# A change to a kernel

A Trainium2 kernel in Tile for eight cores. Each change is traced through the code before it is run; then its result is given, and at the end why.

## The inputs

From the reference program:

~~~python
kernel_name = 'mk_adj_preln_d1_adj_512_c73bf2'
_drawn_inputs = setup_float32
def setup_float32(seed: int = 0):
    np.random.seed(seed)
    _w = jnp.asarray
    def _rec_inputs():
        import jax
        import jax.numpy as jnp
        _gk = jax.random.key(0)
        x = -0.0002928 + 1 * jax.random.normal(jax.random.fold_in(_gk, 1), (16, 1024, 512), jnp.float32)
        _w = (1.0 + jnp.arange(1024, dtype=jnp.float32)) ** -0.5
        _w = _w / _w.mean()
        _pij = jnp.clip(0.0078125 * _w[:, None] * _w[None, :], 0.0, 1.0)
        _a = jax.random.uniform(jax.random.fold_in(_gk, 2), (1024, 1024)) < _pij
        _a = jnp.logical_or(_a, jnp.eye(1024, dtype=bool))
        _af = _a.astype(jnp.float32)
        adj = _af
        return x, adj
    x, adj = _rec_inputs()
    def _L0_gnn_setup():
        import jax, jax.numpy as jnp
        import numpy as np
        B, N, D = (4, 2048, 512)
        H, HD = (8, 64)
        key = jax.random.key(0)
        ks = jax.random.split(key, 6)
        x = jax.random.normal(ks[0], (B, N, D), dtype=jnp.float32)
        adj = (jax.random.uniform(ks[1], (N, N)) < 0.1).astype(jnp.float32)
        adj = jnp.maximum(adj, jnp.eye(N, dtype=jnp.float32))
        s = 0.02
        Wq = jax.random.normal(ks[2], (D, H * HD), dtype=jnp.float32) * s
        Wk = jax.random.normal(ks[3], (D, H * HD), dtype=jnp.float32) * s
        Wv = jax.random.normal(ks[4], (D, H * HD), dtype=jnp.float32) * s
        bq = jnp.zeros((H * HD,), dtype=jnp.float32)
        bk = jnp.zeros((H * HD,), dtype=jnp.float32)
        bv = jnp.zeros((H * HD,), dtype=jnp.float32)
        return {'x': x, 'adj': adj, 'Wq': Wq, 'bq': bq, 'Wk': Wk, 'bk': bk, 'Wv': Wv, 'bv': bv}
    _L0_gnn_all = _L0_gnn_setup()
    _L0_gnn_in = {k: v for k, v in _L0_gnn_all.items() if k in ('Wq', 'bq', 'Wk', 'bk', 'Wv', 'bv', )}
    del _L0_gnn_all
    return {
        "x": x,
        "adj": adj,
        "L0_gnn_Wq": _L0_gnn_in["Wq"],
        "L0_gnn_bq": _L0_gnn_in["bq"],
        "L0_gnn_Wk": _L0_gnn_in["Wk"],
        "L0_gnn_bk": _L0_gnn_in["bk"],
        "L0_gnn_Wv": _L0_gnn_in["Wv"],
        "L0_gnn_bv": _L0_gnn_in["bv"],
    }
def setup_float32(seed=0):
    import zlib
    import numpy as np
    out = dict(_drawn_inputs(seed))
    spreads = {'L0_gnn_bq': (0.0, 0.8), 'L0_gnn_bk': (0.0, 0.8), 'L0_gnn_bv': (0.0, 0.1)}
    factors = {'L0_gnn_Wq': 7.476, 'L0_gnn_Wk': 6.99}
    for name, (base, spread) in spreads.items():
        noise = np.random.default_rng([zlib.crc32(name.encode()), seed]).standard_normal(out[name].shape)
        drawn = base * np.exp(spread * noise) if base else spread * noise
        out[name] = jnp.asarray(drawn.astype(out[name].dtype))
    for name, factor in factors.items():
        out[name] = (out[name] * factor).astype(out[name].dtype)
    return out
def setup_inputs():
    return {k: jnp.asarray(v).astype(jnp.bfloat16) for k, v in setup_float32(0).items()}
~~~

## The kernel

This version passes the check below.

~~~python
import concourse.bass as bass
import concourse.tile as tile
from concourse import mybir
from concourse.masks import make_identity
from concourse.libnrt import PhysicalAddress, get_dma_mask_from_physical, logical_to_physical_core_id
ACT = mybir.ActivationFunctionType
ALU = mybir.AluOpType
BF = mybir.dt.bfloat16
F32 = mybir.dt.float32
ET = mybir.EngineType
def input_shard_spec():
    return {}
def kernel(tc, ins, outs):
    nc = tc.nc
    units = [(0, hp, qh * 512, 512) for hp in range(4) for qh in range(2)]
    units += [(1, hp, qh * 512, 512) for hh in ((0, 1), (2, 3)) for qh in range(2) for hp in hh][:6]
    units += [(1, hp, q0, 256) for q0 in (512, 768) for hp in (2, 3)]
    steps = [(u, i) for u, unit in enumerate(units) for i in range(unit[3] // 128)]
    first_step = [steps.index((u, 0)) for u in range(len(units))]
    pieces = [
        (0, range(0, 8), 0, 256),
        (0, range(0, 8), 256, 256),
        (1, range(0, 4), 0, 256),
        (1, range(4, 8), 0, 256),
        (1, range(0, 4), 256, 256),
        (1, range(4, 6), 256, 256),
        (1, range(6, 8), 256, 256),
    ]
    place = []
    for b, hp, q0, qn in units:
        for c, (pb, ts, c0, cn) in enumerate(pieces):
            if pb == b and q0 // 128 in ts and c0 <= hp * 128 < c0 + cn:
                r0 = q0 // 128 - ts[0]
                place.append((c, slice(r0, r0 + qn // 128), slice(hp * 128 - c0, hp * 128 - c0 + 128)))
    opens = {[p[0] for p in place].index(c) for c in range(len(pieces))}
    closes = {len(place) - 1 - [p[0] for p in place][::-1].index(c) for c in range(len(pieces))}
    with tc.sbuf_pool(name="flags", bufs=1) as fp:
        flags = fp.tile([128, 8], F32, name="flags")
        need = fp.tile([1, 1], mybir.dt.int32, name="need")
        fast_path(tc, ins, outs, units, steps, first_step, pieces, place, opens, closes, flags, need)
        bad = nc.values_load(need[0:1, 0:1], min_val=0, max_val=1)
        with tc.If(bad != 0):
            exact_path(tc, ins, outs)
def fast_path(tc, ins, outs, units, steps, first_step, pieces, place, opens, closes, flags, need):
    nc = tc.nc
    x, adj = ins["x"], ins["adj"]
    wq, wk, wv = ins["L0_gnn_Wq"], ins["L0_gnn_Wk"], ins["L0_gnn_Wv"]
    bq, bk, bv = ins["L0_gnn_bq"], ins["L0_gnn_bk"], ins["L0_gnn_bv"]
    out = outs[0]
    G, npieces = len(steps), len(pieces)
    with (
        tc.sbuf_pool(name="const", bufs=1) as cp,
        tc.sbuf_pool(name="work", bufs=1) as wp,
        tc.psum_pool(name="ps", bufs=1) as pp,
    ):
        lands = [
            nc.dram_tensor(f"land{c}", [8, 128, len(ts) * cn], BF, kind="Internal")[:]
            for c, (_, ts, _, cn) in enumerate(pieces)
        ]
        xs = cp.tile([128, 16, 512], BF, name="xs")
        wq_s = cp.tile([128, 4, 512], BF, name="wq_s")
        wk_s = cp.tile([128, 4, 512], BF, name="wk_s")
        wv_s = cp.tile([128, 4, 512], BF, name="wv_s")
        bqk = cp.tile([128, 2, 4], BF, name="bqk")
        bv_s = cp.tile([128, 512], BF, name="bv_s")
        ident = cp.tile([128, 128], BF, name="ident")
        neghalf = cp.tile([128, 4], F32, name="neghalf")
        bqk32 = cp.tile([128, 2, 4], F32, name="bqk32")
        hT = [cp.tile([128, 8, 4, 128], BF, name=f"hT{b}") for b in range(2)]
        hn1 = cp.tile([128, 8, 512], BF, name="hn1")
        QT = [cp.tile([128, 4, 1024], BF, name=f"QT{b}") for b in range(2)]
        KT = [cp.tile([128, 4, 1024], BF, name=f"KT{b}") for b in range(2)]
        V = [cp.tile([128, 8, 8, 65], BF, name=f"V{b}") for b in range(2)]
        maskT = cp.tile([128, 8, 1024], BF, name="maskT")
        sum_all = cp.tile([128, 128], F32, name="sum_all")
        mv = cp.tile([128, 16, 2], F32, name="mv")
        rstd = cp.tile([128, 16], F32, name="rstd")
        pid = nc.sync.partition_id()
        xv = x.rearrange("b (t p) d -> p (b t) d", p=128)[:, bass.ds(pid * 16, 16), :]
        wqv = wq.rearrange("(k p) n -> p k n", p=128)
        nc.scalar.dma_start(out=wq_s[:, 0:2, :], in_=wqv[:, 0:2, :])
        for t in range(4):
            nc.sync.dma_start(out=xs[:, t, :], in_=xv[:, t, :])
        nc.scalar.dma_start(out=wq_s[:, 2:4, :], in_=wqv[:, 2:4, :])
        nc.sync.dma_start(out=wk_s[:], in_=wk.rearrange("(k p) n -> p k n", p=128))
        nc.sync.dma_start(out=xs[:, 4:6, :], in_=xv[:, 4:6, :])
        nc.sync.dma_start(out=xs[:, 6:8, :], in_=xv[:, 6:8, :])
        nc.sync.dma_start(out=wv_s[:], in_=wv.rearrange("(k p) n -> p k n", p=128))
        nc.sync.dma_start_transpose(out=maskT[:, :, 0:512], in_=adj[0:512, :])
        nc.sync.dma_start_transpose(out=maskT[:, :, 512:1024], in_=adj[512:1024, :])
        for t in range(8, 16, 4):
            nc.sync.dma_start(out=xs[:, t : t + 4, :], in_=xv[:, t : t + 4, :])
        warm = cp.tile([128, 512], BF, name="warm")
        nc.vector.memset(warm[:], 0.0)
        nc.vector.memset(flags[:], 1.0)
        with tc.manual_schedule(engines={ET.Pool}):
            make_identity(nc, ident[:])
            nc.gpsimd.memset(neghalf[:], -0.5)
            with nc.allow_non_contiguous_dma("bias"):
                nc.gpsimd.dma_start(out=bqk[:, 0, :], in_=bq.rearrange("(h p) -> p h", p=128))
                nc.gpsimd.dma_start(out=bqk[:, 1, :], in_=bk.rearrange("(h p) -> p h", p=128))
        def ln_stats(ts):
            sts = []
            for n, t in enumerate(ts):
                st = wp.tile([128, 6], F32, name="st", bufs=4)
                sts.append(st)
                nc.vector.bn_stats(out=st[:], in_=xs[:, t, :])
                if n:
                    nc.vector.bn_aggr(out=mv[:, t - 1, :], in_=sts[n - 1][:])
            nc.vector.bn_aggr(out=mv[:, ts[-1], :], in_=sts[-1][:])
        def ln_rstd(ts):
            r, n = rstd[:, ts[0] : ts[-1] + 1], len(ts)
            nc.gpsimd.tensor_scalar(
                out=r, in0=mv[:, ts[0] : ts[-1] + 1, 1], scalar1=1e-5, scalar2=1.0, op0=ALU.add, op1=ALU.mult
            )
            nc.gpsimd.tensor_tensor(out=r, in0=r, in1=neghalf[:, :n], op=ALU.pow)
        def psum(tag, shape, dt):
            return pp.tile(shape, dt, name="f_" + tag, tag="S" if tag == "S" else "FP", bufs=3 if tag == "S" else 2)
        def ln_norm(t, hn):
            nc.vector.tensor_scalar(
                out=hn, in0=xs[:, t, :], scalar1=mv[:, t, 0:1], scalar2=rstd[:, t : t + 1],
                op0=ALU.subtract, op1=ALU.mult,
            )
        def ln_tile(tag, t, eng=1):
            hn = wp.tile([128, 512], BF, name="hn", bufs=4)
            ln_norm(t, hn[:])
            ln_turn(tag, t, hn, eng)
        def ln_turn(tag, t, hn, eng):
            ps = psum(tag, [128, 4, 128], BF)
            for d in range(4):
                nc.tensor.transpose(ps[:, d, :], hn[:, d * 128 : (d + 1) * 128], ident[:])
            relu(hT[0][:, t, :, :], ps[:], eng)
        def relu(dst, src, eng):
            if eng:
                nc.scalar.activation(dst, src, ACT.Relu)
            else:
                nc.vector.tensor_scalar(out=dst, in0=src, scalar1=0.0, scalar2=None, op0=ALU.max)
        def qk_tile(ps, which, t):
            w = wq_s if which == 0 else wk_s
            for d in range(4):
                nc.tensor.matmul(
                    ps[:, t * 128 : (t + 1) * 128], lhsT=w[:, d, 0:128], rhs=hT[0][:, t, d, :],
                    start=(t == 0 and d == 0), stop=(t == 3 and d == 3), skip_group_check=True,
                )
        def mask_ne(half, k0, n):
            m = maskT[:, k0 : k0 + n, half * 512 : (half + 1) * 512]
            nc.vector.tensor_scalar(out=m, in0=m, scalar1=0.0, scalar2=None, op0=ALU.not_equal)
        def bias_residual(t):
            nc.gpsimd.tensor_tensor(out=xs[:, t, :], in0=xs[:, t, :], in1=bv_s[:], op=ALU.add)
        def f_qk(tag, b, which, hp, half, eng=0):
            w = wq_s if which == 0 else wk_s
            ps = psum(tag, [128, 512], F32)
            for d in range(4):
                nc.tensor.matmul(
                    ps[:], lhsT=w[:, d, hp * 128 : (hp + 1) * 128], rhs=hT[b][:, 4 * half : 4 * half + 4, d, :],
                    start=(d == 0), stop=(d == 3),
                )
                if d == 1:
                    yield
            qk_out(ps, b, which, hp, half, eng)
        def qk_out(ps, b, which, hp, half, eng):
            dsl = (QT[b] if which == 0 else KT[b])[:, hp, half * 512 : (half + 1) * 512]
            if eng:
                nc.scalar.activation(dsl, ps[:], ACT.Identity, bias=bqk32[:, which, hp : hp + 1])
            else:
                nc.vector.tensor_scalar(
                    out=dsl, in0=ps[:], scalar1=bqk32[:, which, hp : hp + 1], scalar2=None, op0=ALU.add
                )
        def v_mms(ps, b, kt, ds=range(4)):
            for d in ds:
                nc.tensor.matmul(ps, lhsT=hT[b][:, kt, d, :], rhs=wv_s[:, d, :], start=(d == 0), stop=(d == 3))
        def v_out(ps, b, kt, eng):
            src = ps.rearrange("p (h d) -> p h d", h=8)
            if eng:
                nc.scalar.activation(V[b][:, kt, :, 0:64], src, ACT.Copy)
            else:
                nc.vector.tensor_copy(V[b][:, kt, :, 0:64], src)
        def f_v(tag, b, kt, eng=0):
            ps = psum(tag, [128, 512], F32)
            v_mms(ps[:], b, kt, (0, 1))
            yield
            v_mms(ps[:], b, kt, (2, 3))
            v_out(ps[:], b, kt, eng)
        P, pvt = {}, {}
        def s_step(g):
            u, i = steps[g]
            b, hp, q0, qn = units[u]
            P[(u, i)] = wp.tile([128, 2, 2, 512], BF, name="P", bufs=13)
            tiles = []
            n = 512 // qn
            for r in range(2):
                ps = psum("S", [128, 2, 512], F32)
                for k in range(n):
                    kt = (2 * i + r) * n + k
                    for j in range(2):
                        nc.tensor.matmul(
                            ps[:, j, k * qn : (k + 1) * qn],
                            lhsT=KT[b][64 * j : 64 * j + 64, hp, kt * 128 : (kt + 1) * 128],
                            rhs=QT[b][64 * j : 64 * j + 64, hp, q0 : q0 + qn],
                            start=(k == 0), stop=(k == n - 1), skip_group_check=True,
                        )
                tiles.append(ps)
            return tiles
        def exp_step(g, tiles, r):
            nc.scalar.activation(P[steps[g]][:, r, :, :], tiles[r][:], ACT.Exp, scale=0.125)
        def s_exp(g):
            tiles = s_step(g)
            for r in range(2):
                exp_step(g, tiles, r)
        def mask_step(g):
            u, i = steps[g]
            b, hp, q0, qn = units[u]
            Pt = P[(u, i)]
            if qn == 512:
                m = maskT[:, 2 * i : 2 * i + 2, q0 : q0 + qn].unsqueeze(2).broadcast_to([128, 2, 2, 512])
                nc.vector.tensor_tensor(out=Pt[:], in0=Pt[:], in1=m, op=ALU.mult)
                return
            for r in range(2):
                k0 = (2 * i + r) * 2
                m = maskT[:, k0 : k0 + 2, q0 : q0 + qn].unsqueeze(1).broadcast_to([128, 2, 2, qn])
                p = Pt[:, r].rearrange("p j (k q) -> p j k q", k=2)
                nc.vector.tensor_tensor(out=p, in0=p, in1=m, op=ALU.mult)
        def pv_step(n, tag):
            u, i = steps[n]
            b, hp, q0, qn = units[u]
            if qn == 512:
                j, half = divmod(i, 2)
                work = [(kt, j) for kt in range(4 * half, 4 * half + 4)]
                begin, end = half == 0, half == 1
            else:
                work = [(kt, j) for kt in range(4 * i, 4 * i + 4) for j in range(2)]
                begin, end = i == 0, i == 1
            if begin:
                pvt[u] = psum(tag, [128, 4, 65], F32)
            pv, w, nq = pvt[u], 512 // qn, qn // 128
            for m, (kt, j) in enumerate(work):
                Pt, r, k = P[(u, kt // (2 * w))], kt // w % 2, kt % w
                for qt in range(nq):
                    nc.tensor.matmul(
                        pv[:, qt if w == 1 else j * nq + qt, :],
                        lhsT=Pt[:, r, j, k * qn + qt * 128 : k * qn + (qt + 1) * 128],
                        rhs=V[b][:, kt, 2 * hp + j, :],
                        start=(begin and m == 0 and qt == 0), stop=(end and m == len(work) - 1 and qt == nq - 1),
                        skip_group_check=True,
                    )
            if end:
                epilogue(u, j if qn == 512 else None)
        tmps, stages, nrec = {}, {}, [0]
        def epilogue(u, j):
            b, hp, q0, qn = units[u]
            pv, nq = pvt[u], qn // 128
            if not j:
                tmps[u] = wp.tile([128, nq, 128], BF, name=f"tmp{nq}", bufs=2)
            tmp = tmps[u]
            sums = sum_all[:, nrec[0] : nrec[0] + 4]
            nrec[0] += 4
            nc.vector.tensor_scalar(out=sums, in0=pv[:, :, 64], scalar1=2.0**-110, scalar2=None, op0=ALU.max)
            rec = wp.tile([128, 4], F32, name="rec", bufs=2)
            nc.vector.reciprocal(out=rec[:], in_=sums)
            dst = tmp[:].rearrange("p t (j d) -> p j t d", j=2) if j is None else tmp[:, :, 64 * j : 64 * j + 64]
            src, rb = pv[:, :, 0:64], rec[:].unsqueeze(2).broadcast_to([128, 4, 64])
            if j is None:
                src, rb = (a.rearrange("p (j t) d -> p j t d", j=2) for a in (src, rb))
            nc.vector.tensor_tensor(out=dst, in0=src, in1=rb, op=ALU.mult)
            if j != 0:
                c, rows, cols = place[u]
                if u in opens:
                    _, ts, _, cn = pieces[c]
                    stages[c] = wp.tile([128, len(ts), cn], BF, name=f"stg{len(ts)}", bufs=2)
                eng = nc.vector if u >= 13 else nc.gpsimd
                t0 = b * 8 + q0 // 128
                eng.tensor_tensor(
                    out=stages[c][:, rows, cols], in0=tmp[:],
                    in1=xs[:, t0 : t0 + nq, hp * 128 : (hp + 1) * 128], op=ALU.add,
                )
                if u in closes:
                    send(c)
        outv = out.rearrange("(r b) (t p) d -> p r b t d", b=2, p=128)
        def engines8(ps, pd):
            mask = get_dma_mask_from_physical(ps, pd)
            picked = [e for e in range(16) if mask >> e & 1][-8:]
            return sum(1 << e for e in picked)
        def send(c):
            b, ts, c0, cn = pieces[c]
            n = len(ts)
            cols = slice(c0, c0 + cn)
            last = c == npieces - 1
            for arm in tc.SwitchCoreId([ET.Pool, ET.SP] + ([ET.Activation] if last else [])):
                rank = arm.logical % 8
                if rank == 0:
                    if c == 0:
                        cc.wait_entry_barrier(synchronizes=lands + [flags[:]])
                    nc.sync.dma_start(out=outv[:, 0, b, ts[0] : ts[-1] + 1, cols], in_=stages[c][:])
                    cc.wait_inc(cc.sems[c], 56, acquire=[lands[c]])
                    landv = lands[c].rearrange("r p (t d) -> p r t d", t=n)
                    for t in range(n):
                        (nc.scalar if last and t % 2 else nc.sync).dma_start(
                            out=outv[:, 1:8, b, ts[t], cols], in_=landv[:, 1:8, t, :]
                        )
                else:
                    dst = logical_to_physical_core_id(arm.logical - rank, arm.node_id_4, trn_type="TRN2")
                    pa = PhysicalAddress.from_phys(dst, node_id=arm.node_id_4)
                    cc.remote_dma(
                        lands[c][rank], stages[c][:].rearrange("p t d -> p (t d)"), remote_sem=cc.sems[c],
                        pid=pa.pnc, routing_id=pa.rid, dma_engine_mask=engines8(arm.pa.phys, dst),
                    )
        proj, seen = [], set()
        for u, (b, hp, q0, qn) in enumerate(units):
            g0, qh = first_step[u], q0 // 512
            for key, due in (((b, 0, hp, qh), g0 - 1), ((b, 1, hp, 0), g0 - 1), ((b, 1, hp, 1), g0 + 1)):
                if key not in seen and u:
                    proj.append((due, f_qk) + key)
                seen.add(key)
        proj.insert(0, (1, f_qk, 0, 1, 0, 1))
        for b in range(2):
            for kt in range(0 if b else 2, 8):
                proj.append((32 * b + 7.5 + (0.7 if kt > 3 else 0), f_v, b, kt))
        proj.sort(key=lambda p: p[0])
        proj = proj[1:]
        plan = {g: [[], []] for g in range(G + 3)}
        nf = 0
        for g in range(2, G):
            want = 3 * (g - 1) if g <= 8 else 21 + 1.52 * (g - 8) if g <= 40 else 69.64 + 1.0 * (g - 40)
            while nf < min(int(want), 2 * len(proj)):
                plan[g][0].append(nf)
                nf += 1
        for n in range(G):
            plan[n + 8 - sum(n >= m for m in (33, 39, 45, 51, 57, 59))][1].append(n)
        active = [None]
        on_act = set()
        for g in range(2, G):
            f = plan[g][0]
            for n in f:
                if n % 2 and (g < 9 and (n // 2) % 2 or 9 <= g < 20 or g >= 20 and n == f[0] and len(f) > 1):
                    on_act.add(n // 2)
        def do_fill(g, n):
            _, fn, *args = proj[n // 2]
            if n % 2 == 0:
                tag = "PV" if g < 8 and n // 2 % 2 else "F"
                active[0] = fn(tag, *args, int(n // 2 in on_act))
                next(active[0])
            else:
                for _ in active[0]:
                    pass
        def do_pv(n):
            pv_step(n, "F" if n >= G - 8 and steps[n][0] % 2 else "PV")
        def safe(dst, c0, c1):
            r = sum_all[:, c0:c1]
            lo = wp.tile([128, c1 - c0], F32, name=f"lo{c0}")
            nc.vector.tensor_scalar(out=lo[:], in0=r, scalar1=2.0**-100, scalar2=None, op0=ALU.is_ge)
            nc.vector.scalar_tensor_tensor(out=lo[:], in0=r, scalar=2.0**100, in1=lo[:], op0=ALU.is_le, op1=ALU.mult)
            nc.vector.tensor_reduce(out=dst, in_=lo[:], axis=mybir.AxisListType.X, op=ALU.min)
        def whole(gen):
            for _ in gen:
                pass
        def bn(t):
            st = wp.tile([128, 6], F32, name="st", bufs=4)
            nc.vector.bn_stats(out=st[:], in_=xs[:, t, :])
            return st
        def aggr(t, st):
            nc.vector.bn_aggr(out=mv[:, t, :], in_=st[:])
        with tc.manual_schedule(engines={ET.PE, ET.Activation, ET.DVE, ET.Pool}):
            wps = psum("F", [128, 512], F32)
            for n in range(21):
                nc.tensor.matmul(wps[:], lhsT=warm[:, 0:128], rhs=warm[:], start=True, stop=True)
            ln_stats([0, 1])
            ln_stats([2, 3])
            ln_rstd([0, 1])
            nc.gpsimd.tensor_copy(bqk32[:], bqk[:])
            ln_rstd([2, 3])
            nc.gpsimd.dma_start(out=bv_s[:], in_=bv.rearrange("(o n) -> o n", o=1).broadcast_to([128, 512]))
            hns = [wp.tile([128, 512], BF, name="hn", bufs=8) for t in range(8)]
            for t in range(4):
                ln_norm(t, hns[t][:])
            qps = psum("F", [128, 512], F32)
            kps = psum("PV", [128, 512], F32)
            for t in range(3):
                ln_turn("S", t, hns[t], int(t < 2))
            qk_tile(qps, 0, 0)
            qk_tile(kps, 1, 0)
            ln_turn("S", 3, hns[3], 0)
            for t in range(1, 4):
                qk_tile(qps, 0, t)
                qk_tile(kps, 1, t)
            qk_out(qps, 0, 0, 0, 0, 1)
            qk_out(kps, 0, 1, 0, 0, 1)
            ln_stats([4, 5])
            ln_rstd([4, 5])
            ln_stats([6, 7])
            ln_rstd([6, 7])
            for b in range(2):
                nc.gpsimd.memset(V[b][:, :, :, 64:65], 1.0)
            s_exp(0)
            s_exp(1)
            def turn2(tag, t):
                ps = psum(tag, [128, 2, 4, 128], BF)
                for r in range(2):
                    for d in range(4):
                        nc.tensor.transpose(ps[:, r, d, :], hns[t + r][:, d * 128 : (d + 1) * 128], ident[:])
                return ps
            for t in range(4, 8):
                ln_norm(t, hns[t][:])
            ps45 = turn2("F", 4)
            ps67 = turn2("PV", 6)
            relu(hT[0][:, 4:6, :, :], ps45[:], 0)
            relu(hT[0][:, 6:8, :, :], ps67[:], 0)
            vps = psum("S", [128, 2, 512], F32)
            v_mms(vps[:, 0, :], 0, 0)
            v_out(vps[:, 0, :], 0, 0, 1)
            whole(f_qk("F", 0, 1, 0, 1, 0))
            v_mms(vps[:, 1, :], 0, 1)
            v_out(vps[:, 1, :], 0, 1, 1)
            mask_ne(0, 0, 8)
            mask_step(0)
            cc = None
            for g in range(2, G + 1):
                fills, pvs = plan[g]
                if g < G:
                    tiles = s_step(g)
                    exp_step(g, tiles, 0)
                first = fills[:1] if fills and (fills[0] % 2 or len(fills) > 1) else []
                if not (first and first[0] % 2 == 0):
                    mask_step(g - 1)
                for n in first:
                    do_fill(g, n)
                if g < G:
                    exp_step(g, tiles, 1)
                if first and first[0] % 2 == 0:
                    mask_step(g - 1)
                for n in pvs:
                    do_pv(n)
                for n in fills[len(first) :]:
                    do_fill(g, n)
                if g == 2:
                    for t in range(8):
                        bias_residual(t)
                if g == 4:
                    mask_ne(1, 0, 8)
                if 6 <= g < 14:
                    ln_stats([g + 2])
                    if g % 2:
                        ln_rstd([g + 1, g + 2])
                if g in (9, 11, 13, 15):
                    ln_norm(g - 1, hn1[:, g - 9, :])
                    ln_norm(g, hn1[:, g - 8, :])
                if g in (12, 16):
                    t0 = g - 12
                    h2 = hn1[:, t0 : t0 + 4, :].rearrange("p t d -> p (t d)")
                    nc.vector.tensor_scalar(out=h2, in0=h2, scalar1=0.0, scalar2=None, op0=ALU.max)
                    nc.sync.dma_start_transpose(
                        out=hT[1][:, t0 : t0 + 4, :, :].rearrange("p t d q -> p (t d) q"), in_=h2
                    )
                if 16 <= g < 24:
                    bias_residual(g - 8)
                if g == 18:
                    ctx = tc.collective(replica_groups=[list(range(8))], shared_outs=lands + [flags[:]], sems=npieces + 1)
                    cc = ctx.__enter__()
            flags_mine = cp.tile([128, 2], F32, name="flags_mine")
            for g in range(G + 1, G + 3):
                for n in plan[g][1]:
                    do_pv(n)
                if g == G + 1:
                    safe(flags_mine[:, 0:1], 0, 120)
            safe(flags_mine[:, 1:2], 120, 128)
            mine = cp.tile([128, 1], F32, name="mine")
            nc.vector.tensor_tensor(out=mine[:], in0=flags_mine[:, 0:1], in1=flags_mine[:, 1:2], op=ALU.mult)
            for arm in tc.SwitchCoreId([ET.Pool]):
                rank = arm.logical % 8
                if rank == 0:
                    cc.wait_inc(cc.sems[npieces], 56, acquire=[flags[:]])
                    nc.gpsimd.tensor_copy(flags[:, 0:1], mine[:])
                else:
                    dst = logical_to_physical_core_id(arm.logical - rank, arm.node_id_4, trn_type="TRN2")
                    pa = PhysicalAddress.from_phys(dst, node_id=arm.node_id_4)
                    cc.remote_dma(
                        flags[:, rank : rank + 1], mine[:], remote_sem=cc.sems[npieces],
                        pid=pa.pnc, routing_id=pa.rid, dma_engine_mask=engines8(arm.pa.phys, dst),
                    )
            worst = cp.tile([128, 1], F32, name="worst")
            nc.vector.tensor_reduce(out=worst[:], in_=flags[:], axis=mybir.AxisListType.X, op=ALU.min)
            ones = cp.tile([128, 1], F32, name="ones")
            nc.vector.memset(ones[:], 1.0)
            nps = psum("F", [1, 1], F32)
            nc.tensor.matmul(nps[:], lhsT=worst[:], rhs=ones[:], start=True, stop=True)
            nc.vector.tensor_scalar(out=need[:], in0=nps[:], scalar1=127.5, scalar2=None, op0=ALU.is_lt)
        ctx.__exit__(None, None, None)
def exact_path(tc, ins, outs):
    nc = tc.nc
    x, adj, out = ins["x"], ins["adj"], outs[0]
    with (
        tc.sbuf_pool(name="ex", bufs=1) as cp,
        tc.sbuf_pool(name="ew", bufs=2) as wp,
        tc.psum_pool(name="ep", bufs=1) as pp,
    ):
        ident = cp.tile([128, 128], F32, name="eident")
        make_identity(nc, ident[:])
        identb = cp.tile([128, 128], BF, name="eidentb")
        nc.vector.tensor_copy(identb[:], ident[:])
        neghalf = cp.tile([128, 8], F32, name="eneghalf")
        nc.vector.memset(neghalf[:], -0.5)
        w, bias = [], []
        for k in "qkv":
            wb = cp.tile([128, 4, 512], BF, name=f"ewb{k}")
            nc.sync.dma_start(out=wb[:], in_=ins[f"L0_gnn_W{k}"].rearrange("(k p) n -> p k n", p=128))
            wf = cp.tile([128, 4, 512], F32, name=f"ew{k}")
            nc.vector.tensor_copy(wf[:], wb[:])
            w.append(wf)
            bb = cp.tile([128, 512], BF, name=f"eb{k}")
            nc.sync.dma_start(
                out=bb[:], in_=ins[f"L0_gnn_b{k}"].rearrange("(o n) -> o n", o=1).broadcast_to([128, 512])
            )
            bias.append(bb)
        adj_s = cp.tile([128, 8, 1024], BF, name="eadj")
        nc.sync.dma_start(out=adj_s[:], in_=adj.rearrange("(t p) k -> p t k", p=128))
        hidden = cp.tile([128, 8, 1024], F32, name="ehidden")
        nc.vector.tensor_scalar(
            out=hidden[:], in0=adj_s[:], scalar1=0.0, scalar2=-1.0e9, op0=ALU.is_equal, op1=ALU.mult
        )
        with tc.For_i(0, 16, 1) as b:
            xb = cp.tile([128, 8, 512], BF, name="exb")
            xd = x[bass.ds(b, 1), :, :].rearrange("o (t p) d -> p (o t) d", p=128)
            od = out[bass.ds(b, 1), :, :].rearrange("o (t p) d -> p (o t) d", p=128)
            nc.sync.dma_start(out=xb[:], in_=xd)
            hT = cp.tile([128, 4, 1024], F32, name="ehT")
            QKT = [cp.tile([128, 4, 1024], F32, name=f"eT{i}") for i in range(2)]
            V = cp.tile([128, 8, 512], BF, name="eV")
            res = cp.tile([128, 8, 512], BF, name="eres")
            def flip(src, dst):
                ps = pp.tile([128, 4, 128], F32, name="etp")
                for d in range(4):
                    nc.tensor.transpose(ps[:, d, :], src[:, d * 128 : (d + 1) * 128], ident[:])
                nc.vector.tensor_copy(dst, ps[:])
            for t in range(8):
                st = wp.tile([128, 6], F32, name="est")
                mv = wp.tile([128, 2], F32, name="emv")
                nc.vector.bn_stats(out=st[:], in_=xb[:, t, :])
                nc.vector.bn_aggr(out=mv[:], in_=st[:])
                r = wp.tile([128, 1], F32, name="er")
                nc.gpsimd.tensor_scalar(out=r[:], in0=mv[:, 1:2], scalar1=1e-5, scalar2=1.0, op0=ALU.add, op1=ALU.mult)
                nc.gpsimd.tensor_tensor(out=r[:], in0=r[:], in1=neghalf[:, 0:1], op=ALU.pow)
                h = wp.tile([128, 512], F32, name="eh")
                nc.vector.tensor_scalar(
                    out=h[:], in0=xb[:, t, :], scalar1=mv[:, 0:1], scalar2=r[:], op0=ALU.subtract, op1=ALU.mult
                )
                nc.vector.tensor_scalar(out=h[:], in0=h[:], scalar1=0.0, scalar2=None, op0=ALU.max)
                flip(h, hT[:, :, t * 128 : (t + 1) * 128])
            for t in range(8):
                for i in range(3):
                    ps = pp.tile([128, 512], F32, name="eps")
                    for d in range(4):
                        nc.tensor.matmul(
                            ps[:], lhsT=hT[:, d, t * 128 : (t + 1) * 128], rhs=w[i][:, d, :],
                            start=(d == 0), stop=(d == 3),
                        )
                    if i == 2:
                        nc.vector.tensor_tensor(out=V[:, t, :], in0=ps[:], in1=bias[i][:], op=ALU.add)
                    else:
                        y = wp.tile([128, 512], F32, name="ey")
                        nc.vector.tensor_tensor(out=y[:], in0=ps[:], in1=bias[i][:], op=ALU.add)
                        flip(y, QKT[i][:, :, t * 128 : (t + 1) * 128])
            for h in range(8):
                hp, rows = h // 2, slice(64 * (h % 2), 64 * (h % 2) + 64)
                for t in range(8):
                    ps = pp.tile([128, 2, 512], F32, name="esc")
                    for half in range(2):
                        nc.tensor.matmul(
                            ps[:, half, :], lhsT=QKT[0][rows, hp, t * 128 : (t + 1) * 128],
                            rhs=QKT[1][rows, hp, half * 512 : (half + 1) * 512], start=True, stop=True,
                        )
                    sc = wp.tile([128, 1024], F32, name="es")
                    nc.vector.scalar_tensor_tensor(
                        out=sc[:], in0=ps[:].rearrange("p a b -> p (a b)"), scalar=0.125, in1=hidden[:, t, :],
                        op0=ALU.mult, op1=ALU.add,
                    )
                    m = wp.tile([128, 1], F32, name="em")
                    nc.vector.tensor_reduce(out=m[:], in_=sc[:], axis=mybir.AxisListType.X, op=ALU.max)
                    nc.vector.tensor_scalar(out=m[:], in0=m[:], scalar1=-1.0, scalar2=None, op0=ALU.mult)
                    p = wp.tile([128, 1024], BF, name="ep")
                    total = wp.tile([128, 1], F32, name="etot")
                    nc.scalar.activation(p[:], sc[:], ACT.Exp, bias=m[:], accum_out=total[:])
                    pT = wp.tile([128, 8, 128], BF, name="epT")
                    pps = pp.tile([128, 8, 128], BF, name="epp")
                    for k in range(8):
                        nc.tensor.transpose(pps[:, k, :], p[:, k * 128 : (k + 1) * 128], identb[:])
                    nc.vector.tensor_copy(pT[:], pps[:])
                    ops = pp.tile([128, 64], F32, name="eo")
                    for k in range(8):
                        nc.tensor.matmul(
                            ops[:], lhsT=pT[:, k, :], rhs=V[:, k, h * 64 : (h + 1) * 64], start=(k == 0), stop=(k == 7)
                        )
                    nc.vector.reciprocal(out=total[:], in_=total[:])
                    nc.vector.scalar_tensor_tensor(
                        out=res[:, t, h * 64 : (h + 1) * 64], in0=ops[:], scalar=total[:, 0:1],
                        in1=xb[:, t, h * 64 : (h + 1) * 64], op0=ALU.mult, op1=ALU.add,
                    )
            nc.sync.dma_start(out=od, in_=res[:])
~~~

## The check

Each version is built for the chip and then run in the instruction-level simulator with its race detector on. The run must end, and the outputs must be finite and agree with the reference within bounds. A version can fail by a data race, a semaphore race, a deadlock, NaN or inf, wrong values, a read of memory that it has not written, or a refusal by the build. The simulator fills memory that was never written with NaN and refuses most reads of bytes that still belong to an earlier tile. Tile gives a tile its slot at its first write; tiles of one tag take their slots in the order in which the code first writes them, while other ready work may be reordered; a deadlock over slots is found when the kernel is built.

## Change 1, to the kernel above

~~~diff
--- before.py
+++ after.py
@@ -13,7 +13,8 @@
 def kernel(tc, ins, outs):
     nc = tc.nc
     units = [(0, hp, qh * 512, 512) for hp in range(4) for qh in range(2)]
-    units += [(1, hp, qh * 512, 512) for hh in ((0, 1), (2, 3)) for qh in range(2) for hp in hh][:6]
+    units += [(1, hp, qh * 512, 512) for qh in range(2) for hp in (0, 1)]
+    units += [(1, 2, 0, 512), (1, 3, 0, 256), (1, 3, 256, 256)]
     units += [(1, hp, q0, 256) for q0 in (512, 768) for hp in (2, 3)]
     steps = [(u, i) for u, unit in enumerate(units) for i in range(unit[3] // 128)]
     first_step = [steps.index((u, 0)) for u in range(len(units))]
@@ -22,18 +23,24 @@
         (0, range(0, 8), 256, 256),
         (1, range(0, 4), 0, 256),
         (1, range(4, 8), 0, 256),
-        (1, range(0, 4), 256, 256),
+        (1, range(0, 2), 256, 256),
+        (1, range(2, 4), 256, 256),
         (1, range(4, 6), 256, 256),
-        (1, range(6, 8), 256, 256),
+        (1, range(6, 7), 256, 256),
+        (1, range(7, 8), 256, 256),
     ]
     place = []
     for b, hp, q0, qn in units:
+        own = range(q0 // 128, (q0 + qn) // 128)
+        hits = []
         for c, (pb, ts, c0, cn) in enumerate(pieces):
-            if pb == b and q0 // 128 in ts and c0 <= hp * 128 < c0 + cn:
-                r0 = q0 // 128 - ts[0]
-                place.append((c, slice(r0, r0 + qn // 128), slice(hp * 128 - c0, hp * 128 - c0 + 128)))
-    opens = {[p[0] for p in place].index(c) for c in range(len(pieces))}
-    closes = {len(place) - 1 - [p[0] for p in place][::-1].index(c) for c in range(len(pieces))}
+            both = [t for t in own if t in ts]
+            if pb == b and both and c0 <= hp * 128 < c0 + cn:
+                hits.append((c, both[0] - own[0], len(both), both[0] - ts[0], hp * 128 - c0))
+        place.append(hits)
+    order = [(c, u) for u, hits in enumerate(place) for c, *_ in hits]
+    opens = {c: min(u for d, u in order if d == c) for c in range(len(pieces))}
+    closes = {c: max(u for d, u in order if d == c) for c in range(len(pieces))}
     with tc.sbuf_pool(name="flags", bufs=1) as fp:
         flags = fp.tile([128, 8], F32, name="flags")
         need = fp.tile([1, 1], mybir.dt.int32, name="need")
@@ -207,6 +214,14 @@
             tiles = s_step(g)
             for r in range(2):
                 exp_step(g, tiles, r)
+        def mask_half(g, r, rows=slice(0, 256), heads=range(2), eng=None):
+            u, i = steps[g]
+            b, hp, q0, qn = units[u]
+            k0, n = (2 * i + r) * 2, rows.stop - rows.start
+            h0, nh = heads[0], len(heads)
+            m = maskT[:, k0 : k0 + 2, q0 + rows.start : q0 + rows.stop].unsqueeze(1).broadcast_to([128, nh, 2, n])
+            p = P[(u, i)][:, r, h0 : h0 + nh].rearrange("p j (k q) -> p j k q", k=2)[:, :, :, rows]
+            (eng or nc.vector).tensor_tensor(out=p, in0=p, in1=m, op=ALU.mult)
         def mask_step(g):
             u, i = steps[g]
             b, hp, q0, qn = units[u]
@@ -215,11 +230,17 @@
                 m = maskT[:, 2 * i : 2 * i + 2, q0 : q0 + qn].unsqueeze(2).broadcast_to([128, 2, 2, 512])
                 nc.vector.tensor_tensor(out=Pt[:], in0=Pt[:], in1=m, op=ALU.mult)
                 return
-            for r in range(2):
-                k0 = (2 * i + r) * 2
-                m = maskT[:, k0 : k0 + 2, q0 : q0 + qn].unsqueeze(1).broadcast_to([128, 2, 2, qn])
-                p = Pt[:, r].rearrange("p j (k q) -> p j k q", k=2)
-                nc.vector.tensor_tensor(out=p, in0=p, in1=m, op=ALU.mult)
+            if g == G - 1:
+                mask_half(g, 0)
+                for k in range(2):
+                    mask_half(g, 1, slice(128 * k, 128 * k + 128))
+            elif g >= G - 6:
+                mask_half(g, 0)
+                mask_half(g, 1, heads=[0])
+                mask_half(g, 1, heads=[1], eng=nc.gpsimd)
+            else:
+                mask_half(g, 0)
+                mask_half(g, 1)
         def pv_step(n, tag):
             u, i = steps[n]
             b, hp, q0, qn = units[u]
@@ -230,6 +251,20 @@
             else:
                 work = [(kt, j) for kt in range(4 * i, 4 * i + 4) for j in range(2)]
                 begin, end = i == 0, i == 1
+            if u == len(units) - 1:
+                if begin:
+                    pvt[u] = [psum("S", [128, 2, 65], F32) for _ in range(2)]
+                for qt in range(2):
+                    for m, (kt, j) in enumerate(work):
+                        nc.tensor.matmul(
+                            pvt[u][qt][:, j, :],
+                            lhsT=P[(u, kt // 4)][:, kt // 2 % 2, j, kt % 2 * 256 + qt * 128 : kt % 2 * 256 + (qt + 1) * 128],
+                            rhs=V[b][:, kt, 2 * hp + j, :], start=(begin and m == 0), stop=(end and m == len(work) - 1),
+                            skip_group_check=True,
+                        )
+                    if end:
+                        last_half(pvt[u][qt], qt)
+                return
             if begin:
                 pvt[u] = psum(tag, [128, 4, 65], F32)
             pv, w, nq = pvt[u], 512 // qn, qn // 128
@@ -263,18 +298,34 @@
                 src, rb = (a.rearrange("p (j t) d -> p j t d", j=2) for a in (src, rb))
             nc.vector.tensor_tensor(out=dst, in0=src, in1=rb, op=ALU.mult)
             if j != 0:
-                c, rows, cols = place[u]
-                if u in opens:
-                    _, ts, _, cn = pieces[c]
-                    stages[c] = wp.tile([128, len(ts), cn], BF, name=f"stg{len(ts)}", bufs=2)
-                eng = nc.vector if u >= 13 else nc.gpsimd
                 t0 = b * 8 + q0 // 128
-                eng.tensor_tensor(
-                    out=stages[c][:, rows, cols], in0=tmp[:],
-                    in1=xs[:, t0 : t0 + nq, hp * 128 : (hp + 1) * 128], op=ALU.add,
+                for c, r0, n, s0, c0 in place[u]:
+                    nc.gpsimd.tensor_tensor(
+                        out=stage(u, c)[:, s0 : s0 + n, c0 : c0 + 128], in0=tmp[:, r0 : r0 + n, :],
+                        in1=xs[:, t0 + r0 : t0 + r0 + n, hp * 128 : (hp + 1) * 128], op=ALU.add,
+                    )
+                    if u == closes[c]:
+                        send(c)
+        def stage(u, c):
+            if u == opens[c]:
+                _, ts, _, cn = pieces[c]
+                stages[c] = wp.tile([128, len(ts), cn], BF, name=f"stg{len(ts)}", bufs=2)
+            return stages[c]
+        def last_half(pv, k):
+            b, hp, q0, _ = units[-1]
+            c, r0, _, _, c0 = place[-1][k]
+            sums = sum_all[:, nrec[0] : nrec[0] + 2]
+            nrec[0] += 2
+            nc.vector.tensor_scalar(out=sums, in0=pv[:, :, 64], scalar1=2.0**-110, scalar2=None, op0=ALU.max)
+            rec = wp.tile([128, 2], F32, name="rec2", bufs=2)
+            nc.vector.reciprocal(out=rec[:], in_=sums)
+            t, d0 = b * 8 + q0 // 128 + r0, hp * 128
+            for j in range(2):
+                nc.vector.scalar_tensor_tensor(
+                    out=stages[c][:, 0, c0 + 64 * j : c0 + 64 * j + 64], in0=pv[:, j, 0:64], scalar=rec[:, j : j + 1],
+                    in1=xs[:, t, d0 + 64 * j : d0 + 64 * j + 64], op0=ALU.mult, op1=ALU.add,
                 )
-                if u in closes:
-                    send(c)
+            send(c)
         outv = out.rearrange("(r b) (t p) d -> p r b t d", b=2, p=128)
         def engines8(ps, pd):
             mask = get_dma_mask_from_physical(ps, pd)
@@ -307,7 +358,7 @@
         proj, seen = [], set()
         for u, (b, hp, q0, qn) in enumerate(units):
             g0, qh = first_step[u], q0 // 512
-            for key, due in (((b, 0, hp, qh), g0 - 1), ((b, 1, hp, 0), g0 - 1), ((b, 1, hp, 1), g0 + 1)):
+            for key, due in (((b, 0, hp, qh), g0 - 1), ((b, 1, hp, 0), g0 - 1), ((b, 1, hp, 1), g0 + (1 if qn == 512 else 0))):
                 if key not in seen and u:
                     proj.append((due, f_qk) + key)
                 seen.add(key)
@@ -320,7 +371,7 @@
         plan = {g: [[], []] for g in range(G + 3)}
         nf = 0
         for g in range(2, G):
-            want = 3 * (g - 1) if g <= 8 else 21 + 1.52 * (g - 8) if g <= 40 else 69.64 + 1.0 * (g - 40)
+            want = 3 * (g - 1) if g <= 8 else 21 + 1.52 * (g - 8) if g <= 40 else 69.64 + 1.1 * (g - 40)
             while nf < min(int(want), 2 * len(proj)):
                 plan[g][0].append(nf)
                 nf += 1
@@ -419,7 +470,7 @@
                     tiles = s_step(g)
                     exp_step(g, tiles, 0)
                 first = fills[:1] if fills and (fills[0] % 2 or len(fills) > 1) else []
-                if not (first and first[0] % 2 == 0):
+                if not (first and first[0] % 2 == 0) and g < G:
                     mask_step(g - 1)
                 for n in first:
                     do_fill(g, n)
@@ -427,6 +478,8 @@
                     exp_step(g, tiles, 1)
                 if first and first[0] % 2 == 0:
                     mask_step(g - 1)
+                if g == G - 1:
+                    mask_step(g)
                 for n in pvs:
                     do_pv(n)
                 for n in fills[len(first) :]:
~~~

### Trace

1. Hunks in diff order.
 - `units`: in batch 1, (1,3,0,512) becomes two 256-wide units.
 - `pieces`: nine instead of seven, which touches `lands`, `cc.sems` and stage tags `stg2`, `stg1`.
 - `place` becomes a list of hits per unit; `opens` and `closes` become dicts.
 - `mask_half` is new, and some masking moves to Pool.
 - `pv_step` gets a branch for the last unit, with two tiles of PSUM tag "S".
 - `epilogue`, `stage` and `last_half` change stage writes, `sum_all` columns and tag `rec2`.
 - The due of the second K half, the fill rate, and the position of the last mask change.

2. Units and steps. There are 8+4+1+2+4 = 19 units: u0..u12 of 512, u13..u18 of 256. Steps are 13*4 + 6*2 = 64, so G stays 64. u12 has steps 48..51, u13 52,53, u14 54,55, u15 56,57, u16 58,59, u17 60,61, u18 62,63. Is `sum_all` still filled exactly? 13*2*4 = 104, five units of 4 give 124, and `last_half` adds 2+2, making 128. `safe(…, 0, 120)` runs at g=65 after `do_pv(63)`, since 63+8-6 = 65. No column is read unwritten.

3. Do the hits select correct rows? u12 owns rows 0..3: piece 4 gives (4,0,2,0,0) and piece 5 gives (5,2,2,0,0). u13 (hp 3, rows 0,1) gives (4,0,2,0,128); u14 gives (5,0,2,0,128). u15 and u16 land in piece 6. u17 gives (7,0,1,0,0) and (8,1,1,0,0); u18 gives the same with column 128. In `epilogue`, `tmp[:, r0 : r0 + n, :]` for u12, piece 5 is rows 2,3, paired with xs rows t0+2, t0+3 = 10,11. Columns 0..127 come from hp 2 and 128..255 from hp 3, so each stage is full when sent. closes are 3, 7, 9, 11, 13, 14, 16, 18, 18: sends run 0..8 in order. The first send follows step 15 at g=23, after `cc` is set at g=18.

4. Does any projection arrive late? 43 entries remain after `proj[1:]`, so 86 half fills. Entry k is complete when int(want) reaches 2k+2.
 - V of batch 1 ends at entry 33, needing 68. want(39) = 21+1.52*31 = 68.12, so g=39; `do_pv(32)` runs at g=40.
 - Entry 34, Q(1,1), needs 70: g=41 gives 70.74, due 43.
 - Entry 36, K(2,0), needs 74: g=44 gives 74.04, due 47.
 - Entry 37, K(2,1), needs 76: g=46, due 49.
 - Entry 39, K(3,0), needs 80: g=50, due 51.
 - Entry 40, K(3,1), needs 82: g=52 gives 82.84. u13 reads key tiles 4..7 at step 53, so the new due of g0 = 52 is exact, and it is met.
 - Entry 41, Q(2,1), needs 84: g=54, before step 56. Entry 42, Q(3,1), needs 86: g=55 gives 86.14, before step 58.
 Every QT and KT slice is written before the `s_step` that reads it.

5. Masks. For g=58..62 all units are 256 wide, so the half form is legal. `mask_half(g, 1, heads=[1], eng=nc.gpsimd)` takes `P[…][:, r, 1:2]` as [128,1,2,256] and m as [128,1,2,256]. Both sit in SBUF, so Pool may touch them. At g=63, `plan[63][0]` is empty, since fills ended at 55; `mask_step(62)` comes from the first branch and `mask_step(63)` after `exp_step(63, 1)`. At g=64, `g < G` is false, so no second mask of 63 occurs (with 0/1 masks it would have been harmless). Its three calls cover r=0 and both 128-column halves of r=1. Is each mask before its product? pv 60 runs at g=62 with mask 60 at 61; pv 61 at 63 with mask 61 at 62; 62 at 64; 63 at 65. Pool writes and PE reads of P are tile accesses, whose semaphores are generated.

6. P has 13 slots. In steady state P(4u) is last read by pv 4u+2 at g = 4u+10, so 11 tiles live. At the tail, P(48) and P(49) go at g=55, P(50) and P(51) also at 55, then P(52) at 56. At g=55 only 48..55 live. No exp waits on a later instruction.

7. The last unit. At n=62 two "S" tiles are opened. Tag S has 3 slots; the tiles of `s_step(63)` hold two, released by exps already earlier on ScalarE, and the remaining slot belonged to step 62. First writes follow code order, qt 0 then qt 1. Each [128,2,65] F32 is 520 B in its own slot. Within a bank, does `start` at m=0 damage j=1? It clears the bank's bits before anything is accumulated; m=1 with j=1 finds clear bits and overwrites, as the Trainium skill states in its PSUM page. At n=63 `begin` is false, so both columns groups add. Operands: kt 4 gives P(u,1), r=0, k=0; kt 7 gives r=1, k=1, matching `s_step`'s kt = (2i+r)*2+k. DVE reads tile 0 while PE writes tile 1: separate slots mean separate banks.

8. `last_half`: `sums` [128,2], `rec2` [128,2], then `scalar_tensor_tensor` with one PSUM tensor, one SBUF tensor and an SBUF pointer scalar. The Trainium skill allows one PSUM tensor input for VectorE, and pointer scalars do not count. t is 14 and 15, d0 = 384, c0 = 128; shapes are [128,64] throughout. Stages 7 and 8 were created by u17 on Pool.

9. Slots and queues. `stg2` now serves pieces 4, 5, 6 with two slots: piece 6 opens at u15 and needs piece 4's slot, sent at u13. On rank 0 that read is an SP DMA behind waits for pieces 0..3, which only other cores' sends satisfy; the printed sends of ranks 1..7 name no later step of rank 0. Thus no cycle appears. `tmp2` alternates two slots, and its Pool readers precede the next DVE write in code. FP holds at most one pv tile and one fill.

10. Send. With 9 pieces, `sems=npieces + 1` gives ten, each piece using its own; the wait of 56 is 7 senders times 8 engines. Pieces 7 and 8 have [128,256] sources matching `lands[c][rank]`. For c=8, n=1, so t=0 goes to SP and the Activation arm is empty on every rank; ranks 1..7 already showed it with an empty arm. The builder's treatment of a wholly empty engine is not printed.

11. Space. Const is about 119 KiB, P 52, hn 8, stages 15, the rest a few: near 199 KiB against about 208. `stg1` adds 1 KiB; the margin stays around 9 KiB.

12. Weighing. No traced place leads to a fault. The riskiest new access is the two-tile accumulation in tag "S", closed by `start=(begin and m == 0)` with separate slots; next is the K half due at step 53, met by want(52) = 82.84. Residual doubt lies in the empty Activation arm and in the unseen collective code. The forecast is that the version passes.

Verdict before the run: it passes the check (chance of passing: 87 in 100).

### Result

The version passed the check.

## Why change 1 passed

A near version read memory that it had not written, or went out of bounds:

~~~text
concourse.bass_interp.WorkerFailure: Worker process crashed during simulation: 1 (exit code 1), 2 (exit code 1), 3 (exit code 1), 4 (exit code 1), 5 (exit code 1), 6 (exit code 1), 7 (exit code 1), 8 (exit code 1)
Worker 1 raised RuntimeError: Attempt to read data for sbuf tensor KT1_123 (id: 23) accessed memory that's uninitialized
(The other workers' errors are in this exception's `raised`, and on stderr.)
~~~

From that version to this one:

~~~diff
--- before.py
+++ after.py
@@ -15,5 +15,6 @@
     units = [(0, hp, qh * 512, 512) for hp in range(4) for qh in range(2)]
     units += [(1, hp, qh * 512, 512) for qh in range(2) for hp in (0, 1)]
-    units += [(1, hp, q0, 256) for q0 in range(0, 1024, 256) for hp in (2, 3)]
+    units += [(1, 2, 0, 512), (1, 3, 0, 256), (1, 3, 256, 256)]
+    units += [(1, hp, q0, 256) for q0 in (512, 768) for hp in (2, 3)]
     steps = [(u, i) for u, unit in enumerate(units) for i in range(unit[3] // 128)]
     first_step = [steps.index((u, 0)) for u in range(len(units))]
@@ -358,5 +359,5 @@
         for u, (b, hp, q0, qn) in enumerate(units):
             g0, qh = first_step[u], q0 // 512
-            for key, due in (((b, 0, hp, qh), g0 - 1), ((b, 1, hp, 0), g0 - 1), ((b, 1, hp, 1), g0 + 1)):
+            for key, due in (((b, 0, hp, qh), g0 - 1), ((b, 1, hp, 0), g0 - 1), ((b, 1, hp, 1), g0 + (1 if qn == 512 else 0))):
                 if key not in seen and u:
                     proj.append((due, f_qk) + key)
@@ -371,5 +372,5 @@
         nf = 0
         for g in range(2, G):
-            want = 3 * (g - 1) if g <= 8 else 21 + 1.52 * (g - 8) if g <= 40 else 69.64 + 1.0 * (g - 40)
+            want = 3 * (g - 1) if g <= 8 else 21 + 1.52 * (g - 8) if g <= 40 else 69.64 + 1.1 * (g - 40)
             while nf < min(int(want), 2 * len(proj)):
                 plan[g][0].append(nf)
@@ -394,5 +395,5 @@
                     pass
         def do_pv(n):
-            pv_step(n, "F" if n >= G - 16 and steps[n][0] % 2 else "PV")
+            pv_step(n, "F" if n >= G - 8 and steps[n][0] % 2 else "PV")
         def safe(dst, c0, c1):
             r = sum_all[:, c0:c1]
~~~

The easiest place to break is the filling of `KT[1]` just before the narrow units. `s_step(g)` is issued before that trip's fills, so a projection must finish by trip g-1. Entry k of `proj` finishes once `int(want)` reaches 2k+2.

In the near version, `for q0 in range(0, 1024, 256) for hp in (2, 3)` gave unit (1,3,0,256) steps 50 and 51. K(3,0) is entry 39 and needs 80; `69.64 + 1.0 * (g - 40)` first gives that at g=51. K(3,1), entry 40, needs 82, reached at g=53. Step 50 therefore read an unwritten slice of `KT[1]`. It is the first such read in code order, and the message reports that fault on `KT1_123`, though it names no step.

Here `(1, 2, 0, 512)` moves that unit to steps 52 and 53, and the factor 1.1 completes the halves at g=50 (80.64) and g=52 (82.84). Neither edit suffices: at 1.1 the old units would still finish K(3,0) in trip 50, after its read; at 1.0 the new units would finish K(3,1) in trip 53, after its read (both not run). The original kernel lived with 1.0 because its 512-wide unit first read that half at step 54.

The deciding rule is code order: a read written before its producer gets no dependency on it.

On a chip. No chip run of this version is shown, and a pass in the simulator leaves that open.

The trace in hindsight. The forecast was right. Step 4 decided it: the needs 80, 82, 84 and 86 and the trips 50, 52, 54 and 55 recount correctly, including `want(52)` = 82.84 for the read at step 53.

Step 9 is false in "FP holds at most one pv tile and one fill": in the prologue `qps` and `kps`, two projection tiles, are live together in that tag.

The pass settles step 10's doubt: the Activation arm that is empty on every rank for the last piece builds. Step 10 left the builder there to unprinted lines. It also settles, for the simulator, step 12's doubt over the unprinted collective code with nine pieces.

To carry over. When attention units are narrowed or reordered against a paced projection plan, recompute for each K and Q half the trip that finishes it and the first step that reads it; where scores are issued before that trip's fills, the finish must come at least one trip earlier.
